# A change to a kernel

A Trainium2 kernel in Tile. Each change is traced through the code before it is run; then its result is given, and at the end why.

## The inputs

From the reference program:

~~~python
kernel_name = 'mk_adaln_d2_jaxref_r8_4f40ed'
~~~

The reference program's inputs, by name, type and shape:

~~~text
L0_attn_x: float32 [16, 512, 128]
L0_attn_w_attn: float32 [128, 384]
L0_attn_w_proj: float32 [128, 128]
L0_ffn_W_r: float32 [128, 128]
L0_ffn_W_k: float32 [128, 128]
L0_ffn_W_v: float32 [128, 128]
L0_ffn_mu_r: float32 [128]
L0_ffn_mu_k: float32 [128]
L0_c: float32 [16, 128]
L0_wmod: float32 [128, 768]
L1_attn_Wq: float32 [128, 128]
L1_attn_Wk: float32 [128, 128]
L1_attn_Wv: float32 [128, 128]
L1_attn_Wg: float32 [128, 128]
L1_attn_Wo: float32 [128, 128]
L1_attn_gn_w: float32 [128]
L1_attn_gn_b: float32 [128]
L1_ffn_Wqkv: float32 [384, 128]
L1_ffn_bqkv: float32 [384]
L1_ffn_Wo: float32 [128, 128]
L1_ffn_bo: float32 [128]
L1_ffn_g1: float32 [128]
L1_ffn_be1: float32 [128]
L1_ffn_g2: float32 [128]
L1_ffn_be2: float32 [128]
L1_ffn_Wg: float32 [8, 128]
L1_ffn_W1: float32 [8, 128, 512]
L1_ffn_b1: float32 [8, 512]
L1_ffn_W2: float32 [8, 512, 128]
L1_ffn_b2: float32 [8, 128]
L1_c: float32 [16, 128]
L1_wmod: float32 [128, 768]
~~~

## The kernel

This version passes the check below. Parts that the changes do not touch are left out, as marked.

~~~python
import math
from contextlib import ExitStack
from itertools import repeat
import numpy as np
import concourse.bass as bass
import concourse.tile as tile
from concourse import mybir
from concourse._compat import with_exitstack
from concourse.masks import make_identity
F32 = mybir.dt.float32
BF16 = mybir.dt.bfloat16
U32, I32 = mybir.dt.uint32, mybir.dt.int32
AF = mybir.ActivationFunctionType
ALU = mybir.AluOpType
AX = mybir.AxisListType
P = 128
B, T, C = 16, 512, 128
NH, HD = 16, 8
MH, MD = 4, 32
NE, DF = 8, 512
NFC = DF // P
NBLK = 16
CH = 32
NCH = T // CH
NG = T // P
NC = P // CH
HV = HD + 1
RG, RH = 4, 4
GRP = 8
DUO = 2 * B
WIDTH = 5
SPACE, SPACE2 = 10.0, 4.0
NX = WIDTH + 1
LATE = 12
LANDING = 4.5
RATE, DELAY = 230.0, 2.2
EARLY = 9
NTILE, NW, NIN, NHID = 7, 5, 6, 3
NBANK = 8
NVAL, NATT = 3, 2
ND = P // DUO
LN_EPS = 1e-5
DEN_EPS = 1e-6
NEG = -1e30
TS = 2 * P
REGION = B * T + TS
SPARE = NE * REGION
ROUTED = [2] * (NBLK // 2 - 1) + [1, 1]
PICKS = [0, 1] + [4] * (NBLK // 2 - 3) + [2, 0]
MOST, MOST_G = max(PICKS), 4 * max(ROUTED)
NPAIR = B * T // TS - sum(PICKS)
NROW = 7
NSLOT = NPAIR + NE - 1
NPART = NPAIR * 2
R_RES, R_X, R_LOG, R_G, R_ID, R_END = np.cumsum([0, C, C, NE, C, 1]).tolist()
E_W1, E_W2, E_B1, E_B2, E_END = np.cumsum([0, DF, DF, NFC, 1]).tolist()
NONE = 1 << 20
V_MUR, V_MUK, V_GNW, V_GNB, V_BQ, V_BK, V_BV, V_BO, V_G1, V_BE1, V_G2, V_BE2 = range(12)
NVEC = 12
NMOD = 7
NGATE = NMOD - 1
# ... lines 62 to 70 left out
) = np.cumsum(
    [
        0, P, RH * HV, RH, CH, NE, P, P, 4 * NBLK, NSLOT, NPART, NE, MOST * NE, MOST * NE, MOST * NE,
        3, 1, 2 * T, 2 * T,
    ]
).tolist()
def constants():
    f32 = np.float32
    c = np.zeros((P, K_END), f32)
    r = np.arange(P)
    c[:, K_BLK : K_BLK + P] = r[:, None] // HD == r[None, :] // HD
    c[:, K_OWN : K_OWN + RH * HV] = r[:, None] % RH == np.arange(RH * HV)[None, :] // HV
    c[:, K_HEAD : K_HEAD + RH] = r[:, None] % RH == np.arange(RH)[None, :]
    c[:, K_CAUSAL : K_CAUSAL + CH] = r[:, None] % CH <= np.arange(CH)[None, :]
    c[:, K_RANK : K_RANK + NE] = NE - np.arange(NE, dtype=f32)
    same = r[:, None] % DUO // B == r[None, :] % DUO // B
    c[:, K_MASK : K_MASK + P] = np.where(same, f32(0.0), f32(NEG))
    time = np.arange(T).reshape(NC, NG, CH).transpose(1, 0, 2).ravel()
    inv_freq = f32(1.0) / f32(10000.0) ** (np.arange(0, HD, 2, dtype=f32) / f32(HD))
    freqs = inv_freq[r % (RH * HD) // RH % (HD // 2)][:, None] * time.astype(f32)[None, :]
    head = r // (RH * HD) * RH + r % RH
    gamma = 1.0 - 2.0 ** (-5.0 - head.astype(np.float64))
    decay = gamma[:, None] ** (time.astype(np.float64) - T // 2)[None, :]
    for a, by in enumerate((decay * HD**-0.5, 1.0 / decay)):
        c[:, K_COS + a * T : K_COS + (a + 1) * T] = np.cos(freqs) * by
        c[:, K_SIN + a * T : K_SIN + (a + 1) * T] = np.sin(freqs) * by
# ... lines 97 to 111 left out
class Chain:
    def __init__(self, steps, ready, rank, of=None):
        self.steps, self.ready, self.rank, self.of = steps, ready, rank, of
        self.next, self.parts, self.ended = "", 0, False
    def start(self, until):
        at = self.ready
        if self.next:
            at = max(at, until.get(self.next[0], 0.0))
        return at, self.next.endswith("-"), self.rank, self.ready
def queued(chains, apart, width, rank=lambda n: n, now=[0.0], side=(), behind=0):
    chains, whole, begin, free = iter(chains), [], 0.0, 0.0
    running = [Chain(steps, 0.0, -1) for steps in side]
# ... lines 124 to 163 left out
def tile_adaln(ctx: ExitStack, tc: tile.TileContext, x, wa, wb, vec, wex, const, out):
    nc = tc.nc
    mm = nc.tensor.matmul
    tt, ts = nc.vector.tensor_tensor, nc.vector.tensor_scalar
    stt = nc.vector.scalar_tensor_tensor
    cp = ctx.enter_context(tc.tile_pool(name="const", bufs=1))
    dp = ctx.enter_context(tc.tile_pool(name="dram", bufs=1, space=bass.MemoryType.DRAM))
    token_rows = dp.tile([B * T, R_LOG], F32, name="token_rows")
    sorted_rows = dp.tile([SPARE + TS, R_END], F32, name="sorted_rows")
    mod_rows = dp.tile([B, NMOD * C], F32, name="mod_rows")
    blocks = ExitStack()
    ap = blocks.enter_context(tc.tile_pool(name="causal", bufs=1))
    wa_sb = ap.tile([P, A_END - A_ATTN], F32, name="wa_sb")
    wa_mod = ap.tile([P, A_ATTN], F32, name="wa_mod")
    trig = ap.tile([P, K_END - K_COS], F32, name="trig")
    vec_sb = cp.tile([P, NVEC], F32, name="vec_sb")
    con = cp.tile([P, K_COS], F32, name="con")
    wb_mod = ap.tile([P, B_Q], F32, name="wb_mod")
    wb_sb = cp.tile([P, B_END - B_Q], F32, name="wb_sb")
    wk = blocks.enter_context(tc.tile_pool(name="work", bufs=1))
    rp = blocks.enter_context(tc.tile_pool(name="rec", bufs=1))
    p1 = blocks.enter_context(tc.tile_pool(name="ps1", bufs=1, space=bass.MemoryType.PSUM))
    def bank_at(n):
        return p1.tile([P, T], F32, tag=f"bank{n}", name="bank")
    def own(b, shape, tag, bufs=1):
        return wk.tile(shape, F32, tag=f"{tag}{b % WIDTH}", name=tag, bufs=bufs)
    def of_set(a, shape, tag):
        return wk.tile(shape, F32, tag=f"{tag}_{a}", name=tag, bufs=1)
    def work(tag, b, bufs=1):
        return own(b, [P, T], tag, bufs)
    free_values, free_sets, now = [], [], [0.0]
    free_banks = list(range(NBANK))
    def taken(free):
        yield ""
        while not free:
            yield "D0.5"
        return free.pop(0)
    held = {}
    def banks(n):
        yield ""
        while len(free_banks) < n:
            yield "D0.5"
        got = []
        for _ in range(n):
            at = free_banks.pop(0)
            t = bank_at(at)
            held[id(t)] = (at, t)
            got.append(t)
        return got
    def bank():
        (t,) = yield from banks(1)
        return t
    def back(*tiles):
        for t in tiles:
            free_banks.append(held.pop(id(t))[0])
    X, here, done = {}, {}, set()
    def loaded(b):
        X[b] = wk.tile([P, NG, C], F32, tag=f"x{b % NX}", name="x", bufs=1)
        nc.sync.dma_start(out=X[b], in_=x[b].rearrange("(g p) c -> p g c", p=P))
    def after(flag):
        yield ""
        while flag not in done:
            yield "D0.5"
    def landed_at(what):
        yield ""
        while what not in here:
            yield "D0.5"
        yield "D%.1f" % max(0.0, here[what] - now[0])
    order = ExitStack()
# ... lines 233 to 247 left out
    def wa_col(at, n=C):
        return wa_sb[:, at - A_ATTN : at - A_ATTN + n]
    def wb_col(at, n=C):
        return wb_sb[:, at - B_Q : at - B_Q + n]
    def wcol(sb, at, n=C):
        return sb[:, at : at + n]
    def v(i):
        return vec_sb[:, i : i + 1]
    def groups(t):
        return t.rearrange("p (g m) -> p g m", m=P)
    blk = wcol(con, K_BLK)
    own_head = wcol(con, K_OWN, RH * HV)
    causal = wcol(con, K_CAUSAL, CH)
    mask = wcol(con, K_MASK)
    mu = vec_sb[:, V_MUR : V_MUK + 1]
    ident = cp.tile([P, P], F32, name="ident")
    lneps = cp.tile([P, 1], F32, name="lneps")
    eps4 = cp.tile([P, NG], F32, name="eps4")
    power = cp.tile([P, NG], F32, name="power")
    avg = cp.tile([P, P], F32, name="avg")
    cen = cp.tile([P, P], F32, name="cen")
    keep = rp.tile([P, RH * HV, NCH], F32, name="keep")
    omu = cp.tile([P, 2], F32, name="omu")
    gain = cp.tile([P, C], F32, name="gain")
    wvt = cp.tile([P, C], F32, name="wvt")
    wv1 = cp.tile([P, C], F32, name="wv1")
    cen_h = cp.tile([P, P], F32, name="cen_h")
    wrot = ap.tile([P, 2, P], F32, name="wrot")
    wend = ap.tile([P, 3, C], F32, name="wend")
    v_heads, v_chunks, states, values, v_rows = [], [], [], [], []
    for n in range(NVAL):
        v_heads.append(rp.tile([P, NCH, RH, RG * HV], F32, name=f"v_heads{n}"))
        v_chunks.append(rp.tile([P, NG, 2, NH * HV], F32, name=f"v_chunks{n}"))
        values.append(rp.tile([P, NG, NH, HV], F32, name=f"values{n}"))
        v_rows.append(dp.tile([CH, NCH, NH * HV], F32, name=f"v_rows{n}"))
    for n in range(NATT):
        states.append(rp.tile([P, RG, RH * HV, NCH], F32, name=f"states{n}"))
    def blanks():
        yield "G1.4"
        make_identity(nc, ident)
        nc.gpsimd.memset(lneps, LN_EPS)
        nc.gpsimd.memset(eps4, LN_EPS)
        nc.gpsimd.memset(power, -0.5)
        yield "G1.8"
        for t in values:
            nc.gpsimd.memset(t, 1.0)
        done.add("values")
        yield "G0.8"
        nc.gpsimd.memset(keep, 1.0)
        nc.gpsimd.memset(keep[:, :, 0:1], 0.0)
        for n in range(NATT):
            yield "G2.0"
            nc.gpsimd.memset(states[n], 0.0)
            free_sets.append(n)
        yield "G0.2"
        nc.gpsimd.memset(avg, 1.0 / C)
    def blank_values():
        for n in range(NVAL):
            yield "V1.1"
            nc.vector.memset(v_chunks[n], 0.0)
            yield "V2.1"
            nc.vector.memset(v_heads[n], 0.0)
            yield from after("values")
            free_values.append(n)
    mods = [cp.tile([P, 6, B], F32, name=f"mod{n}") for n in range(2)]
    mod0, mod1 = mods
    def modulation(n, sb, lands):
        yield "D%.1f" % lands
        yield "A0.3"
        ct = sb[:, 0:B]
        sg = cp.tile([P, B], F32, name=f"mod{n}_sg")
# ... lines 319 to 323 left out
        for i in range(6):
            mm(
                ps[:, i * B : (i + 1) * B],
                lhsT=sb[:, B + i * C : B + (i + 1) * C],
# ... lines 328 to 335 left out
        for i in (1, 4):
            ts(m[:, i, :], m[:, i, :], 1.0, None, ALU.add)
        done.add(f"mod{n}")
        yield "V0.8"
        for i in (2, 5):
            g = m[:, i, :]
            sign = cp.tile([P, B], F32, name=f"mod{n}_s{i}")
            ts(sign, g, 0.0, 2.0, ALU.is_ge, ALU.mult)
            ts(sign, sign, -1.0, None, ALU.add)
            size = cp.tile([P, B], F32, name=f"mod{n}_a{i}")
            stt(size, g, -1.0, g, ALU.mult, ALU.max)
            stt(g, size, 0.25, sign, ALU.max, ALU.mult)
    def gates():
        yield [modulation(0, wa_mod, 4.5), modulation(1, wb_mod, 9.0)]
        yield "V0.6"
        ts(omu, mu, -1.0, 1.0, ALU.mult, ALU.add)
        gbe2 = cp.tile([P, B], F32, name="gbe2")
        ts(gbe2, mod1[:, 5, :], v(V_BE2), None, ALU.mult)
        gg2 = cp.tile([P, B], F32, name="gg2")
        ts(gg2, mod1[:, 5, :], v(V_G2), None, ALU.mult)
        shift = cp.tile([P, B], F32, name="shift")
        ts(shift, mod1[:, 3, :], v(V_BO), None, ALU.add)
        of_entry = (mod0[:, 2], mod0[:, 5], mod1[:, 2], gbe2, mod1[:, 4], shift, gg2)
        got = yield from banks(2)
        yield "P1.6"
        for n, m in enumerate(of_entry):
            nc.tensor.transpose(got[n // 4][0:B, n % 4 * C : (n % 4 + 1) * C], m, ident)
        yield "V1.2"
        mod_sb = of_set(NATT - 1, [P, RG, T], "sc").rearrange("p r t -> p (r t)")[0:B, 0 : NMOD * C]
        for n, ps in enumerate(got):
            at = slice(4 * n * C, min(NMOD, 4 * n + 4) * C)
            nc.vector.tensor_copy(mod_sb[:, at], ps[0:B, 0 : at.stop - at.start])
        back(*got)
        yield "S0.5"
        nc.sync.dma_start(out=mod_rows, in_=mod_sb)
        here["rows"] = now[0] + 2.5
        done.add("omu")
        yield "D20.0"
        for n in range(GRP):
            yield "S0.5"
            nc.sync.dma_start(out=gain[n * B : (n + 1) * B], in_=mod_rows[:, NGATE * C :])
    def end_weights():
        yield "D10.5"
        yield "V0.6"
        nc.vector.tensor_copy(wend[:, 0], wa_col(A_PROJ))
        ts(wend[:, 1], wa_col(A_V), 0.5, None, ALU.mult)
        ts(wend[:, 2], wb_mod[:, B_O : B_O + C], 0.5, None, ALU.mult)
        done.add("wend")
    def turned_weights():
        yield "D20.0"
        yield "V0.9"
        tt(cen, ident, avg, ALU.subtract)
        wrot_v = wrot.rearrange("p a (r d) -> p (a r) d", d=RH * HD)
        wqk = wb_col(B_Q, 2 * C).rearrange("p (n d) -> p n d", d=RH * HD)
        half = RH * HD // 2
        ts(wrot_v[:, :, 0:half], wqk[:, :, half:], -1.0, None, ALU.mult)
        nc.vector.tensor_copy(wrot_v[:, :, half:], wqk[:, :, 0:half])
        ts(cen_h, blk, -1.0 / HD, None, ALU.mult)
        tt(cen_h, cen_h, ident, ALU.add)
        ps = yield from bank()
        yield "P0.4"
        nc.tensor.transpose(ps[:, 0:C], wb_col(B_V), ident)
        yield "V0.3"
        nc.vector.tensor_copy(wvt, ps[:, 0:C])
        yield "P0.5"
        mm(ps[:, C : 2 * C], lhsT=wvt, rhs=cen_h, start=True, stop=True)
        yield "V0.3"
        nc.vector.tensor_copy(wv1, ps[:, C : 2 * C])
        back(ps)
        done.add("turned")
    def apart(group, inst):
        tc.declare_no_dep(inst, group=group, reason="rows of different tokens")
        tc.add_to_no_dep_group(group, inst)
# ... lines 409 to 430 left out
    def turned(xn, b, m, i, dst, parts):
        ps = yield from bank()
        yield "P0.9"
        for g in range(NG):
            nc.tensor.transpose(parts(ps)[:, g], xn[:, g, :], ident)
        yield "A0.8"
        nc.scalar.activation(
            dst, ps, AF.Identity, bias=m[:, i, b : b + 1], scale=m[:, i + 1, b : b + 1]
        )
        back(ps)
    def norm(b, m, i, dst, parts):
        xn = groups(work("q", b))
        yield from normed(b, xn)
        yield from after("mod0" if m is mod0 else "mod1")
        yield from turned(xn, b, m, i, dst, parts)
    by_time = token_rows.rearrange("(g p s) k -> s p g k", s=B, p=P)
    def closing_weights(b, w):
        yield from landed_at("rows")
        yield "S0.6"
        nc.sync.dma_start(
            out=w.rearrange("p n c -> p (n c)"),
            in_=mod_rows[b : b + 1, 0 : NGATE * C].to_broadcast([P, NGATE * C]),
        )
        yield "D4.0"
        yield from after("wend")
        yield "G1.0"
        nc.gpsimd.tensor_tensor(w[:, 0:3], w[:, 0:3], wend, ALU.mult)
        done.add(("w", b))
    def spread(t):
        return t.rearrange("p (g c s) -> p c g s", g=NG, c=NC)
    def at_chunk(ch):
        return ch % NG * NC + ch // NG
    def by_token(ps, src, w):
        for g in range(NG):
            mm(
                groups(ps)[:, g, :],
                lhsT=groups(src)[:, g, :],
                rhs=w,
                start=True,
                stop=True,
            )
    def spread_values(b, h, wv, a):
        vt = values[a]
        here.pop(("chunks", a), None)
        here.pop(("heads", a), None)
        v_ps = yield from bank()
        yield "P1.0"
        by_token(v_ps, h, wv)
        yield "A0.6"
        nc.scalar.copy(
            vt.rearrange("p g n k -> p (g n) k")[:, :, 0:HD],
            v_ps.rearrange("p (n d) -> p n d", d=HD),
        )
        back(v_ps)
        yield Begun([handed_out(a)])
    def handed_out(a):
        vt, vh, vc, vr = values[a], v_heads[a], v_chunks[a], v_rows[a]
        rows = vt.rearrange("p g n k -> p g (n k)")
        yield "S0.6"
        nc.sync.dma_start(
            out=vr.rearrange("s (c g) k -> c s (g k)", c=NC), in_=rows.rearrange("p g k -> p (g k)")
        )
        lands = now[0] + 3.6
        yield "S2.6"
        for c in range(NC):
            at = slice(c * CH, (c + 1) * CH)
            nc.sync.dma_start(out=vc[at, :, c % 2], in_=rows[at])
        here["chunks", a] = now[0] + 5.0
        yield "D%.1f" % max(0.0, lands - now[0] - 2.6)
        yield "S2.6"
        for n in range(RH):
            nc.sync.dma_start(
                out=vh[n * CH : (n + 1) * CH, :, n],
                in_=vr[:, :, n * RG * HV : (n + 1) * RG * HV],
            )
        here["heads", a] = now[0] + 5.0
    def masked(a, k):
        t = of_set(a, [P, NCH, RH, CH], "kh")
        for n in range(RH):
            nc.scalar.activation(
                t[:, :, n, :],
                k.rearrange("p (n s) -> p n s", s=CH),
                AF.Copy,
                scale=con[:, K_HEAD + n : K_HEAD + n + 1],
            )
        return t
    def attended(b, own_values, q, k):
        vh, vc = v_heads[own_values], v_chunks[own_values]
        own_set = yield from taken(free_sets)
        state, o_ps = states[own_set], []
        sc = of_set(own_set, [P, RG, T], "sc")
        def states_before():
            kt_ps = yield from bank()
            yield "P0.7"
            for g in range(NG):
                nc.tensor.transpose(groups(kt_ps)[:, g, :], groups(k)[:, g, :], ident)
            yield "V0.7"
            kt = work("h", b)
            nc.vector.tensor_copy(kt, kt_ps)
            back(kt_ps)
            yield from landed_at(("chunks", own_values))
            d_ps = yield from banks(2)
            for g in range(NG):
                yield "P0.35"
                for r in range(RG):
                    for n in range(2):
                        rows = slice(n * 64, (n + 1) * 64)
                        mm(
                            d_ps[n][r * 32 : (r + 1) * 32, 0 : 2 * NG * RH * HV].rearrange(
                                "p (c g j) -> p c g j", c=2, g=NG
                            )[:, :, g],
                            lhsT=groups(kt)[rows, g, r * 32 : (r + 1) * 32],
                            rhs=vc[rows, g].rearrange("p c (m k) -> p (c m) k", m=RH)[
                                :, :, r * HV : (r + 1) * HV
                            ],
                            start=True,
                            stop=True,
                        )
            added = of_set(own_set, [P, RH * HV, NCH], "added")
            for n in range(2):
                yield "V0.65"
                tt(
                    added.rearrange("p j c -> p c j")[:, n * NCH // 2 : (n + 1) * NCH // 2, :],
                    d_ps[n][:, 0 : 2 * NG * RH * HV].rearrange("p (c j) -> p c j", j=RH * HV),
                    own_head.unsqueeze(1).to_broadcast([P, NCH // 2, RH * HV]),
                    ALU.mult,
                )
            back(*d_ps)
            yield "V1.35"
            nc.vector.tensor_tensor_scan(
                added.rearrange("p j n -> p (j n)"),
                keep.rearrange("p j n -> p (j n)"),
                added.rearrange("p j n -> p (j n)"),
                0.0,
                ALU.mult,
                ALU.add,
            )
            yield [copied(n, added) for n in range(2)]
        def copied(n, sums):
            yield "G1.5" if n else "A1.4"
            for r in range(n, RG, 2):
                rows = slice(r * 32, (r + 1) * 32)
                copy = nc.gpsimd.tensor_copy if n else nc.scalar.copy
                copy(state[rows, r], sums[rows])
        def within_chunks():
            yield "A2.7"
            kh = masked(own_set, k)
            by_block = q.rearrange("p (n s) -> p n s", s=CH)
            past = []
            def causal_only(rr, st_ps):
                yield "V1.3"
                for r, t in enumerate(st_ps):
                    tt(
                        sc[:, 2 * rr + r].rearrange("p (n t) -> p n t", t=CH),
                        t.rearrange("p (n t) -> p n t", t=CH),
                        causal.unsqueeze(1).to_broadcast([P, NCH, CH]),
                        ALU.mult,
                    )
                back(*st_ps)
                yield ""
                past.append(rr)
            for rr in range(2):
                s_ps = yield from banks(2)
                yield "P1.4"
                for n in range(NG):
                    for c in range(NC):
                        for r in range(2):
                            rows = slice((2 * rr + r) * 32, (2 * rr + r + 1) * 32)
                            at = at_chunk(n * NC + c)
                            mm(
                                groups(s_ps[r])[c * CH : (c + 1) * CH, n],
                                lhsT=by_block[rows, at],
                                rhs=kh[rows, at].rearrange("p m s -> p (m s)"),
                                start=True,
                                stop=True,
                            )
                yield "A1.2"
                for r in range(2):
                    nc.scalar.copy(sc[:, 2 * rr + r], s_ps[r])
                back(*s_ps)
                st_ps = yield from banks(2)
                yield "P1.25"
                for r in range(2):
                    for n in range(NG):
                        nc.tensor.transpose(
                            groups(st_ps[r])[:, n], groups(sc[:, 2 * rr + r])[:, n], ident
                        )
                yield Begun([causal_only(rr, st_ps)])
            yield ""
            while not past:
                yield "D0.1"
            yield from landed_at(("heads", own_values))
            o_ps.extend((yield from banks(2)))
            for r in range(RG):
                while len(past) <= r // 2:
                    yield "D0.1"
                yield "P0.45"
                for n in range(2):
                    for c, a in turns:
                        g = 2 * a + n
                        k0 = (n * RG + r) * RH * HV
                        mm(
                            o_ps[a][c * CH : (c + 1) * CH, k0 : k0 + RH * HV],
                            lhsT=groups(sc[:, r])[:, g, c * CH : (c + 1) * CH],
                            rhs=vh[:, g * NC + c, :, r * HV : (r + 1) * HV],
                            start=n == 0 and r == 0,
                            stop=False,
                            skip_group_check=True,
                        )
        turns = [(c, (c + d) % 2) for d in range(2) for c in range(NC)]
        yield [states_before(), within_chunks()]
        for n in range(2):
            yield "P1.2"
            for c, a in turns:
                ch = (2 * a + n) * NC + c
                if ch:
                    mm(
                        o_ps[a][c * CH : (c + 1) * CH, n * NH * HV : (n + 1) * NH * HV],
                        lhsT=q.rearrange("p (n s) -> p n s", s=CH)[:, at_chunk(ch)],
                        rhs=state[:, :, :, ch - 1].rearrange("p r j -> p (r j)"),
                        start=False,
                        stop=n == 1,
                        skip_group_check=True,
                    )
        free_values.append(own_values)
        free_sets.append(own_set)
        return o_ps, [o[:, 0 : 2 * NH * HV].rearrange("p (n k) -> p n k", k=HV) for o in o_ps]
    def closed(b, y, w, finish):
        y_ps = yield from bank()
        yield "P0.7"
        for g in range(NG):
            nc.tensor.transpose(groups(y_ps)[:, g, :], groups(y)[:, g, :], ident)
        yt = work("h", b)
        yield from finish(yt, y_ps)
        yield from after(("w", b))
        pr = yield from bank()
        yield "P1.1"
        by_token(pr, yt, w)
        yield "V0.8"
        xb = X[b].rearrange("p g c -> p (g c)")
        tt(xb, xb, pr, ALU.add)
        back(pr)
    def next_entry(b):
        yield "S0.6"
        loaded(b)
        here["x", b] = now[0] + 4.5
    def linear_attention(b):
        w = own(b, [P, NGATE, C], "gated")
        yield Begun([closing_weights(b, w)] + [next_entry(b + 1)] * (WIDTH <= b < B - 1))
        yield from landed_at(("x", b))
        h = work("h", b)
        yield from norm(b, mod0, 0, h, spread)
        own_values = yield from taken(free_values)
        qk = [work(tag, b) for tag in "qk"]
        def queries_and_keys():
            qk_ps = yield from banks(2)
            yield "P1.9"
            for a in range(2):
                mm(qk_ps[a], lhsT=wa_col(A_ATTN + a * C), rhs=h, start=True, stop=True)
            yield [positive(a, qk_ps[a]) for a in range(2)]
        def positive(a, ps):
            yield "A1.3"
            t = qk[a]
            nc.scalar.activation(t, ps, AF.Relu, scale=-1.0)
            nc.scalar.activation(t, t, AF.Exp, scale=-1.0)
            yield "V0.7"
            stt(t, ps, 0.0, t, ALU.max, ALU.add)
            back(ps)
        yield [
            queries_and_keys(),
            spread_values(b, h, wa_col(A_ATTN + 2 * C), own_values),
        ]
        o_ps, halves = yield from attended(b, own_values, *qk)
        y = work("q", b)
        for a, o in enumerate(halves):
            yield "V1.0"
            rd = own(b, [P, 2 * NH], "rd", bufs=2)
            ts(rd, o[:, :, HD], DEN_EPS, None, ALU.add)
            nc.vector.reciprocal(rd, rd)
            tt(
                y[:, a * 2 * C : (a + 1) * 2 * C].rearrange("p (n d) -> p n d", d=HD),
                o[:, :, 0:HD],
                rd.unsqueeze(2).to_broadcast([P, 2 * NH, HD]),
                ALU.mult,
            )
            back(o_ps[a])
        def finish(yt, y_ps):
            yield "A0.6"
            nc.scalar.copy(yt, y_ps)
            back(y_ps)
        yield from closed(b, y, w[:, 0], finish)
        return w
    def channel_mix(b, w):
        hs = work("h", b)
        yield from norm(b, mod0, 3, hs, groups)
        yield "G1.1"
        late = work("th", b)
        nc.scalar.mul(late[:, 0:1], hs[:, 0:1], -1.0)
        nc.gpsimd.tensor_tensor(late[:, 1:T], hs[:, 0 : T - 1], hs[:, 1:T], ALU.subtract)
        xk, xr = work("k", b), work("q", b)
        yield from after("omu")
        for n, t in ((1, xk), (0, xr)):
# ... lines 733 to 735 left out
        yield "P2.0"
        mm(k_ps, lhsT=wa_col(A_K), rhs=xk, start=True, stop=True)
        by_token(r_ps, xr, wa_col(A_R))
        yield "A1.9"
        th = work("th", b)
        nc.scalar.activation(th, r_ps, AF.Tanh, scale=0.5)
        ka = work("h", b)
        nc.scalar.activation(ka, k_ps, AF.Relu)
        nc.scalar.activation(ka, ka, AF.Square)
        back(r_ps, k_ps)
        vp = yield from bank()
        yield "P1.1"
        by_token(vp, ka, w[:, 1])
        yield "V0.8"
        stt(th, th, 1.0, vp, ALU.add, ALU.mult)
        back(vp)
        yield "G1.3"
        xb = X[b].rearrange("p g c -> p (g c)")
        nc.gpsimd.tensor_tensor(xb, xb, th, ALU.add)
    def retention(b, w):
        yield from after("turned")
        h = work("h", b)
        yield from norm(b, mod1, 0, h, spread)
        own_values = yield from taken(free_values)
        qk = {}
        def summed(a, t, rot):
            yield "G1.3"
            nc.gpsimd.tensor_tensor(t, t, rot, ALU.add)
            qk[a] = t
        def queries_and_keys():
            for a in range(2):
                ps, rot_ps = yield from banks(2)
                yield "P1.9"
                mm(ps, lhsT=wb_col(B_Q + a * C), rhs=h, start=True, stop=True)
                mm(rot_ps, lhsT=wrot[:, a, :], rhs=h, start=True, stop=True)
                yield ""
                while len(qk) < a:
                    yield "D0.1"
                yield "V1.4"
                t, rot = work("qk"[a], b), work("th", b)
                tt(t, ps, wcol(trig, a * T, T), ALU.mult)
                tt(rot, rot_ps, wcol(trig, K_SIN - K_COS + a * T, T), ALU.mult)
                back(ps, rot_ps)
                yield Begun([summed(a, t, rot)]) if a == 0 else [summed(a, t, rot)]
        yield [queries_and_keys(), spread_values(b, h, wv1, own_values)]
        g_ps = yield from bank()
        yield "P1.0"
        mm(
            g_ps.rearrange("p (c g s) -> p c g s", c=NC, g=NG),
            lhsT=wb_col(B_G),
            rhs=spread(h),
            start=True,
            stop=True,
        )
        yield "A0.7"
        gate = work("th", b)
        nc.scalar.activation(gate, g_ps, AF.Tanh, scale=0.5)
        yield "V0.8"
        stt(gate, gate, 1.0, g_ps, ALU.add, ALU.mult)
        back(g_ps)
        o_ps, halves = yield from attended(b, own_values, qk[0], qk[1])
        y = work("q", b)
        def head_norm(a, o):
            yield "A0.4"
            yv = y[:, a * 2 * C : (a + 1) * 2 * C].rearrange("p (n d) -> p n d", d=HD)
            rd = own(b, [P, 2 * NH], "rd", bufs=2)
            nc.scalar.activation(yv, o[:, :, 0:HD], AF.Square)
            yield "V0.4"
            nc.vector.tensor_reduce(rd, yv, AX.X, ALU.add)
            yield "A0.3"
            nc.scalar.activation(rd, rd, AF.Sqrt, bias=lneps, scale=1.0 / HD)
            yield "V0.6"
            nc.vector.reciprocal(rd, rd)
            tt(yv, o[:, :, 0:HD], rd.unsqueeze(2).to_broadcast([P, 2 * NH, HD]), ALU.mult)
            back(o_ps[a])
        yield [head_norm(a, o) for a, o in enumerate(halves)]
        def finish(yt, y_ps):
            yield "A0.8"
            nc.scalar.activation(yt, y_ps, AF.Identity, bias=v(V_GNB), scale=v(V_GNW))
            back(y_ps)
            yield "V0.7"
            tt(yt, yt, gate, ALU.mult)
        yield from closed(b, y, w[:, 2], finish)
    wg = cp.tile([P, NE], F32, name="wg")
    wgc = cp.tile([P, 2, NE], F32, name="wgc")
    tri = cp.tile([P, P], BF16, name="tri")
    ones = cp.tile([P, P], BF16, name="ones")
    CE = C + NE
    w_end = cp.tile([P, 2, CE], F32, name="w_end")
    b_qkv = cp.tile([P, 3], F32, name="b_qkv")
    def router_weights():
        yield "V0.4"
        ts(wg, wb_col(B_GATE, NE), v(V_G1), None, ALU.mult)
        nc.vector.tensor_copy(tri, wcol(con, K_TRI))
        nc.vector.memset(ones, 1.0)
        wg_ps = yield from bank()
        yield "P0.6"
        mm(wg_ps[:, 0:NE], lhsT=cen, rhs=wg, start=True, stop=True)
        mm(
            wg_ps[:, NE : 2 * NE],
            lhsT=v(V_BE1).to_broadcast([P, P]),
            rhs=wb_col(B_GATE, NE),
            start=True,
# ... lines 839 to 847 left out
        wo_ps, bo_ps = yield from banks(2)
        yield "P0.3"
        nc.tensor.transpose(wo_ps[:, 0:C], wb_col(B_O2), ident)
        yield "V0.3"
        nc.vector.tensor_copy(wvt, wo_ps[:, 0:C])
        yield "P1.2"
        mm(wo_ps[:, C:CE], lhsT=wvt, rhs=wgc[:, 0, :], start=True, stop=True)
        for n in range(3):
            mm(
                bo_ps[:, n : n + 1],
                lhsT=wb_col(B_QKV + n * C),
# ... lines 859 to 866 left out
    def blank_rows():
        yield "D60.0"
        blank = con[:, K_NONE + 1 - R_END : K_NONE + 1]
        for e in range(NE + 1):
            yield "S0.7"
            nc.sync.dma_start(
                out=sorted_rows[e * REGION : e * REGION + TS].rearrange("(p a) k -> p a k", a=2),
                in_=blank.unsqueeze(1).to_broadcast([P, 2, R_END]),
            )
            yield "D8.0"
    def both_layers(b):
        w = yield from linear_attention(b)
        yield from channel_mix(b, w)
        yield from retention(b, w)
        yield "G1.3"
        res, xn = work("k", b), groups(work("q", b))
        nc.gpsimd.tensor_tensor(
            groups(res), X[b], w[:, 3].unsqueeze(1).to_broadcast([P, NG, C]), ALU.add
        )
        def residual():
            yield "S0.6"
            nc.sync.dma_start(out=by_time[b, :, :, R_RES:R_X], in_=groups(res))
        def last_norm():
            yield from normed(b, xn)
            for n, op in ((4, ALU.mult), (5, ALU.add)):
                yield "G1.3"
                nc.gpsimd.tensor_tensor(xn, xn, w[:, n : n + 1].to_broadcast([P, NG, C]), op)
            yield "S0.6"
            nc.sync.dma_start(out=by_time[b, :, :, R_X:R_LOG], in_=xn)
        yield [residual(), last_norm()]
        if b == 4:
            yield from router_weights()
    queued(
        (both_layers(b) for b in range(B)),
        repeat(SPACE),
        WIDTH,
        lambda n: min(n, 2 * LATE - n),
        now,
        side=[gates(), blanks(), blank_values(), end_weights(), turned_weights(), blank_rows()],
    )
    order.close()
    blocks.close()
    wk = ctx.enter_context(tc.tile_pool(name="work2", bufs=2))
    tp = ctx.enter_context(tc.tile_pool(name="tiles", bufs=1))
    p1 = ctx.enter_context(tc.tile_pool(name="ps1b", bufs=1, space=bass.MemoryType.PSUM))
    free_banks[:] = range(8)
    free_k, free_att = [0, 1], [0, 1]
    free_tiles, free_w, free_in, free_hid = (list(range(n)) for n in (NTILE, NW, NIN, NHID))
    def work(tag, bufs=2):
        return wk.tile([P, T], F32, tag=tag, name=tag, bufs=bufs)
    def small(shape, tag, dtype=F32, bufs=2):
        return wk.tile(shape, dtype, tag=tag, name=tag, bufs=bufs)
    def table(shape, name, dtype=F32):
        return wk.tile(shape, dtype, name=name, bufs=1)
# ... lines 921 to 932 left out
    for n in range(2):
        t = wk.tile([P, 4 * ND, MH, DUO], F32, name=f"k_own{n}", bufs=1)
        nc.gpsimd.memset(t, 0.0)
        k_own.append(t)
        t = wk.tile([P, 4 * MH, ND, DUO], F32, name=f"att_own{n}", bufs=1)
        nc.vector.memset(t, 0.0)
        att_own.append(t)
    for n in range(NROW):
        t = wk.tile([P, 4, R_END], F32, name=f"rows{n}", bufs=1)
        rows_of.append(t)
    def duos(t):
        return t.rearrange("p (n m) -> p n m", m=DUO)
    def halves(ps):
        return [t[:, 0 : 2 * CE].rearrange("p (g k) -> p g k", k=CE) for t in ps]
    valued = []
    now[0] = 0.0
    busy = [0.0]
    def moved(kb):
        busy[0] = max(busy[0], now[0]) + kb / RATE
        return busy[0] + DELAY
    def wait_until(us):
        return "D%.1f" % max(0.0, us - now[0])
    def attention(i):
        yield ""
        while len(scattered) <= i - NROW:
            yield "D0.5"
        yield wait_until(landed.get(i - NROW, 0.0))
        yield "S0.4"
        row = rows_of[i % NROW]
        nc.sync.dma_start(out=row[:, :, R_RES:R_LOG], in_=by_group[:, 4 * i : 4 * i + 4])
        lands = moved(4 * P * R_LOG / 256)
        if i < NROW:
            yield "G0.9"
            nc.gpsimd.tensor_copy(row[:, :, R_G:R_ID], gain.unsqueeze(1).to_broadcast([P, 4, C]))
        yield ""
        yield wait_until(lands)
# ... lines 969 to 983 left out
        def queries():
            yield "A0.7"
            nc.scalar.activation(q, qk_ps[0], AF.Identity, bias=b_qkv[:, 0:1])
            back(qk_ps[0])
        def keys(odd, step):
            yield step
            for n in range(odd, MH, 2):
                rows = slice(n * MD, (n + 1) * MD)
                src = duos(qk_ps[1])[rows]
                if odd:
                    ts(ko[rows, :, n], src, b_qkv[rows, 1:2], None, ALU.add)
                else:
                    nc.scalar.activation(
                        ko[rows, :, n], src, AF.Identity, bias=b_qkv[rows, 1:2]
                    )
        vt = wk.tile([P, 4, CE], F32, tag="vt", name="vt", bufs=3)
        def values():
            v_ps = yield from banks(2)
            yield "P1.2"
# ... lines 1003 to 1035 left out
        sc = work("sc")
# ... lines 1037 to 1070 left out
        while i not in valued:
# ... lines 1072 to 1086 left out
        nc.scalar.activation(o, ot_ps, AF.Identity, bias=b_qkv[:, 2:3])
# ... lines 1088 to 1136 left out
    def route(k, first, n, eq):
# ... lines 1138 to 1170 left out
        cum = wk.tile([P, NE, ng + 1], F32, tag=f"cum{n}", name="cum", bufs=4)
# ... lines 1172 to 1232 left out
        both = small([P, 2, MOST, MOST * NE], "both")[:, :, 0:npick]
# ... lines 1234 to 1237 left out
        sums = small([P, 2, MOST], "sums")[:, :, 0:npick]
# ... lines 1239 to 1253 left out
        at = next_row[:, 0]
# ... lines 1255 to 1284 left out
        def all_slots(t):
            return t.unsqueeze(1).to_broadcast([P, NSLOT, 2 * NE])
# ... lines 1287 to 1302 left out
        sums = table([P, 3, NSLOT], "slot_sums")
# ... lines 1304 to 1311 left out
        for a, b, n, at in ((0, NPAIR, 2, K_ROW), (NPAIR, NSLOT, 1, K_ROW + 2)):
# ... lines 1313 to 1320 left out
    def expert_tile(picked, at, parts, taken_rows=None):
        n = parts * P
        def part_of(step):
            return step if parts == 2 else step[0] + str(0.6 * float(step[1:]))
# ... lines 1325 to 1327 left out
        row = nc.sync.value_load(picked[0:1, 0, at : at + 1], min_val=0, max_val=SPARE)
        e = nc.sync.value_load(picked[0:1, 1, at : at + 1], min_val=0, max_val=NE - 1)
        w = tp.tile([P, E_END], F32, tag="w", name="w", bufs=NW)
# ... lines 1331 to 1335 left out
        x_in = tp.tile([P, 2, R_END], F32, tag="x_in", name="x_in", bufs=NIN)
# ... lines 1337 to 1349 left out
        y = tp.tile([P, TS], F32, tag="y", name="y", bufs=NTILE)[:, 0:n]
# ... lines 1351 to 1373 left out
        hid += [tp.tile([P, 2 * TS], F32, tag=f"hid{d}", name="hid", bufs=NHID) for d in range(2)]
        yield [half_hidden(d) for d in range(2)]
        o_ps = yield from bank()
# ... lines 1377 to 1395 left out
        st = tp.tile([P, 2, 6], F32, tag="l_st", name="l_st", bufs=NTILE)
        mv = tp.tile([P, 2, 2], F32, tag="l_mv", name="l_mv", bufs=NTILE)
# ... lines 1398 to 1402 left out
        rs = tp.tile([P, 2], F32, tag="l_rs", name="l_rs", bufs=NTILE)[:, 0:parts]
# ... lines 1404 to 1406 left out
        to = tp.tile([P, 2], U32, tag="l_to", name="l_to", bufs=NTILE)[:, 0:parts]
# ... lines 1408 to 1411 left out
        off = tp.tile([P, 2], F32, tag="l_off", name="l_off", bufs=NTILE)[:, 0:parts]
        stt(off, mv[:, 0:parts, 0], -1.0, rs, ALU.mult, ALU.mult)
        yield part_of("A0.95")
        z = tp.tile([P, 2, C], F32, tag="z", name="z", bufs=NTILE)[:, 0:parts]
# ... lines 1416 to 1443 left out
    def last_tiles(upto):
        yield "V9.0"
        picked, taken_rows = slots(upto)
        yield Begun(expert_tile(picked, s, 2 if s < NPAIR else 1, taken_rows) for s in range(NSLOT))
    of_block = [(k, n, sum(ROUTED[:k])) for k, n in enumerate(ROUTED) for _ in range(n)]
    logits = {}
    def attend_and_route(i):
        k, n, first = of_block[i]
        row = yield from attention(i)
        if k not in logits:
            logits[k] = wk.tile([P, MOST_G, NE], F32, tag="logits", name="logits", bufs=4)[:, 0 : 4 * n]
            ready[k] = 0
        at = 4 * (i - first)
        yield from normed_rows(i, row, logits[k][:, at : at + 4])
        ready[k] += 1
        if ready[k] == n:
            yield Begun([route(k, first, n, logits[k])])
    with tc.manual_schedule():
        queued((attend_and_route(i) for i in range(NBLK)), repeat(SPACE2), NROW, now=now, behind=3)
def kernel(**inputs):
# ... lines 1464 to 1466 left out
    def packed(*columns):
        return np.ascontiguousarray(np.concatenate(columns, axis=1))
# ... lines 1469 to 1531 left out
    args = [
        nc.dram_tensor(
# ... lines 1534 to 1537 left out
    args.append(nc.dram_tensor("out_x", (B, T, C), F32, kind="ExternalOutput").ap())
# ... lines 1539 to 1545 left out
~~~

## The check

Each version is built for the chip and then run in the instruction-level simulator with its race detector on. The run must end, and the outputs must be finite and agree with the reference within bounds. A version can fail by a data race, a semaphore race, a deadlock, NaN or inf, wrong values, a read of memory that it has not written, or a refusal by the build. The simulator fills memory that was never written with NaN and refuses most reads of bytes that still belong to an earlier tile. Tile gives a tile its slot at its first write; tiles of one tag take their slots in the order in which the code first writes them, while other ready work may be reordered; a deadlock over slots is found when the kernel is built.

## Change 1, to the kernel above

~~~diff
--- before.py
+++ after.py
@@ -274,14 +274,12 @@
     cen_h = cp.tile([P, P], F32, name="cen_h")
     wrot = ap.tile([P, 2, P], F32, name="wrot")
     wend = ap.tile([P, 3, C], F32, name="wend")
-    v_heads, v_chunks, states, values, v_rows = [], [], [], [], []
+    v_heads, v_chunks, values, v_rows = [], [], [], []
     for n in range(NVAL):
         v_heads.append(rp.tile([P, NCH, RH, RG * HV], F32, name=f"v_heads{n}"))
         v_chunks.append(rp.tile([P, NG, 2, NH * HV], F32, name=f"v_chunks{n}"))
         values.append(rp.tile([P, NG, NH, HV], F32, name=f"values{n}"))
         v_rows.append(dp.tile([CH, NCH, NH * HV], F32, name=f"v_rows{n}"))
-    for n in range(NATT):
-        states.append(rp.tile([P, RG, RH * HV, NCH], F32, name=f"states{n}"))
     def blanks():
         yield "G1.4"
         make_identity(nc, ident)
@@ -295,10 +293,7 @@
         yield "G0.8"
         nc.gpsimd.memset(keep, 1.0)
         nc.gpsimd.memset(keep[:, :, 0:1], 0.0)
-        for n in range(NATT):
-            yield "G2.0"
-            nc.gpsimd.memset(states[n], 0.0)
-            free_sets.append(n)
+        free_sets.extend(range(NATT))
         yield "G0.2"
         nc.gpsimd.memset(avg, 1.0 / C)
     def blank_values():
@@ -517,7 +512,8 @@
     def attended(b, own_values, q, k):
         vh, vc = v_heads[own_values], v_chunks[own_values]
         own_set = yield from taken(free_sets)
-        state, o_ps = states[own_set], []
+        o_ps = []
+        sums = of_set(own_set, [P, RH * HV, NCH], "sums")
         sc = of_set(own_set, [P, RG, T], "sc")
         def states_before():
             kt_ps = yield from bank()
@@ -546,11 +542,10 @@
                             start=True,
                             stop=True,
                         )
-            added = of_set(own_set, [P, RH * HV, NCH], "added")
             for n in range(2):
                 yield "V0.65"
                 tt(
-                    added.rearrange("p j c -> p c j")[:, n * NCH // 2 : (n + 1) * NCH // 2, :],
+                    sums.rearrange("p j c -> p c j")[:, n * NCH // 2 : (n + 1) * NCH // 2, :],
                     d_ps[n][:, 0 : 2 * NG * RH * HV].rearrange("p (c j) -> p c j", j=RH * HV),
                     own_head.unsqueeze(1).to_broadcast([P, NCH // 2, RH * HV]),
                     ALU.mult,
@@ -558,25 +553,17 @@
             back(*d_ps)
             yield "V1.35"
             nc.vector.tensor_tensor_scan(
-                added.rearrange("p j n -> p (j n)"),
+                sums.rearrange("p j n -> p (j n)"),
                 keep.rearrange("p j n -> p (j n)"),
-                added.rearrange("p j n -> p (j n)"),
+                sums.rearrange("p j n -> p (j n)"),
                 0.0,
                 ALU.mult,
                 ALU.add,
             )
-            yield [copied(n, added) for n in range(2)]
-        def copied(n, sums):
-            yield "G1.5" if n else "A1.4"
-            for r in range(n, RG, 2):
-                rows = slice(r * 32, (r + 1) * 32)
-                copy = nc.gpsimd.tensor_copy if n else nc.scalar.copy
-                copy(state[rows, r], sums[rows])
         def within_chunks():
             yield "A2.7"
             kh = masked(own_set, k)
             by_block = q.rearrange("p (n s) -> p n s", s=CH)
-            past = []
             def causal_only(rr, st_ps):
                 yield "V1.3"
                 for r, t in enumerate(st_ps):
@@ -617,44 +604,56 @@
                         )
                 yield Begun([causal_only(rr, st_ps)])
             yield ""
-            while not past:
+            while 0 not in past:
                 yield "D0.1"
             yield from landed_at(("heads", own_values))
             o_ps.extend((yield from banks(2)))
-            for r in range(RG):
-                while len(past) <= r // 2:
-                    yield "D0.1"
-                yield "P0.45"
-                for n in range(2):
-                    for c, a in turns:
-                        g = 2 * a + n
-                        k0 = (n * RG + r) * RH * HV
-                        mm(
-                            o_ps[a][c * CH : (c + 1) * CH, k0 : k0 + RH * HV],
-                            lhsT=groups(sc[:, r])[:, g, c * CH : (c + 1) * CH],
-                            rhs=vh[:, g * NC + c, :, r * HV : (r + 1) * HV],
-                            start=n == 0 and r == 0,
-                            stop=False,
-                            skip_group_check=True,
-                        )
+            yield "P0.9"
+            products(0)
         turns = [(c, (c + d) % 2) for d in range(2) for c in range(NC)]
-        yield [states_before(), within_chunks()]
-        for n in range(2):
-            yield "P1.2"
-            for c, a in turns:
-                ch = (2 * a + n) * NC + c
-                if ch:
+        def out_of(r, g, c):
+            at = (2 * g + r // 2) * RH * HV
+            return o_ps[r % 2][c * CH : (c + 1) * CH, at : at + RH * HV]
+        def products(rr):
+            for g in range(NG):
+                for c, a in turns:
+                    r = 2 * rr + a
                     mm(
-                        o_ps[a][c * CH : (c + 1) * CH, n * NH * HV : (n + 1) * NH * HV],
-                        lhsT=q.rearrange("p (n s) -> p n s", s=CH)[:, at_chunk(ch)],
-                        rhs=state[:, :, :, ch - 1].rearrange("p r j -> p (r j)"),
-                        start=False,
-                        stop=n == 1,
+                        out_of(r, g, c),
+                        lhsT=groups(sc[:, r])[:, g, c * CH : (c + 1) * CH],
+                        rhs=vh[:, g * NC + c, :, r * HV : (r + 1) * HV],
+                        start=rr == 0 and g == 0,
+                        stop=False,
                         skip_group_check=True,
                     )
+        def states(rr):
+            for ch in range(1, NCH):
+                for r in (2 * rr, 2 * rr + 1):
+                    rows = slice(r * 32, (r + 1) * 32)
+                    mm(
+                        out_of(r, ch // NC, ch % NC),
+                        lhsT=q[rows].rearrange("p (n s) -> p n s", s=CH)[:, at_chunk(ch)],
+                        rhs=sums[rows, :, ch - 1],
+                        start=False,
+                        stop=rr == 1,
+                        skip_group_check=True,
+                    )
+        past = []
+        yield [states_before(), within_chunks()]
+        yield "P0.85"
+        states(0)
+        while 1 not in past:
+            yield "D0.1"
+        yield "P1.75"
+        products(1)
+        states(1)
         free_values.append(own_values)
         free_sets.append(own_set)
-        return o_ps, [o[:, 0 : 2 * NH * HV].rearrange("p (n k) -> p n k", k=HV) for o in o_ps]
+        return o_ps, [
+            o[:, 0 : 2 * NH * HV].rearrange("p (n m k) -> p n m k", m=RH, k=HV) for o in o_ps
+        ]
+    def of_half(y, a):
+        return y.rearrange("p (n a m d) -> p a n m d", a=2, m=RH, d=HD)[:, a]
     def closed(b, y, w, finish):
         y_ps = yield from bank()
         yield "P0.7"
@@ -704,13 +703,13 @@
         y = work("q", b)
         for a, o in enumerate(halves):
             yield "V1.0"
-            rd = own(b, [P, 2 * NH], "rd", bufs=2)
-            ts(rd, o[:, :, HD], DEN_EPS, None, ALU.add)
+            rd = own(b, [P, 2 * NH // RH, RH], "rd", bufs=2)
+            ts(rd, o[:, :, :, HD], DEN_EPS, None, ALU.add)
             nc.vector.reciprocal(rd, rd)
             tt(
-                y[:, a * 2 * C : (a + 1) * 2 * C].rearrange("p (n d) -> p n d", d=HD),
-                o[:, :, 0:HD],
-                rd.unsqueeze(2).to_broadcast([P, 2 * NH, HD]),
+                of_half(y, a),
+                o[:, :, :, 0:HD],
+                rd.unsqueeze(3).to_broadcast([P, 2 * NH // RH, RH, HD]),
                 ALU.mult,
             )
             back(o_ps[a])
@@ -797,16 +796,21 @@
         y = work("q", b)
         def head_norm(a, o):
             yield "A0.4"
-            yv = y[:, a * 2 * C : (a + 1) * 2 * C].rearrange("p (n d) -> p n d", d=HD)
-            rd = own(b, [P, 2 * NH], "rd", bufs=2)
-            nc.scalar.activation(yv, o[:, :, 0:HD], AF.Square)
+            yv = of_half(y, a)
+            rd = own(b, [P, 2 * NH // RH, RH], "rd", bufs=2)
+            nc.scalar.activation(yv, o[:, :, :, 0:HD], AF.Square)
             yield "V0.4"
             nc.vector.tensor_reduce(rd, yv, AX.X, ALU.add)
             yield "A0.3"
             nc.scalar.activation(rd, rd, AF.Sqrt, bias=lneps, scale=1.0 / HD)
             yield "V0.6"
             nc.vector.reciprocal(rd, rd)
-            tt(yv, o[:, :, 0:HD], rd.unsqueeze(2).to_broadcast([P, 2 * NH, HD]), ALU.mult)
+            tt(
+                yv,
+                o[:, :, :, 0:HD],
+                rd.unsqueeze(3).to_broadcast([P, 2 * NH // RH, RH, HD]),
+                ALU.mult,
+            )
             back(o_ps[a])
         yield [head_norm(a, o) for a, o in enumerate(halves)]
         def finish(yt, y_ps):
~~~

### Trace

1. Hunks in order.
- Hunk 1 removes the `states` tiles (`[P, RG, 36, 16]`, two of them) from pool `rec`.
- Hunk 2 removes their GpSimd memsets; `free_sets` is filled at once.
- Hunk 3 makes `sums`, tag `sums_{own_set}`, `[128, 36, 16]`, at the top of `attended`.
- Hunk 4 makes `tt` write `sums` in place of `added`.
- Hunk 5 makes the scan run in place on `sums`, removes `copied`, and moves `past` out of `within_chunks`.
- Hunk 6 adds `out_of`, `products(rr)`, `states(rr)` and `of_half`. The output bank becomes `o_ps[r % 2]`, and the state matmuls contract 32 partitions.
- Hunks 7 and 8 make `rd` `[P, 8, 4]` and let the readers use 4-D views of `o` and `y`.

2. First writes of `sums`. The two `tt` calls write chunks 0:8 and 8:16 for all 36 `j` and all 128 partitions before the scan, so every byte is written. The scan already ran in place on `added`, and only the name differs. The tile call comes earlier, but the slot is given at the first write. The tag has `bufs=1` per set, and `free_sets.append(own_set)` follows `states(1)`, the last reader. The next holder of the set therefore writes later in code order, and no slot cycle forms. SBUF shrinks by 2 × 9216 bytes.

3. Removed memsets and copies. The zeros in `state` made the 128-deep contraction block diagonal: `copy(state[rows, r], sums[rows])`. The new matmul reads only `q[rows]` and `sums[rows, :, ch - 1]`, so it needs no zeros. The wait on the copies goes away, and the matmul reads `sums` itself, written by the scan, which is a tracked dependency. `of_set(NATT - 1, ..., "sc")` in `gates` shares tag `sc_1`. Does the earlier `free_sets` let an attention write `sc_1` first? `attended` follows `norm`, which waits for `mod0`. The first attention pops set 0, and set 1 goes to entry 1, about `SPACE` later. With the gates' write first, it is a chain on one tag whose earlier tile is finished without the later one, so it is at most a wait.

4. Columns. `at = (2*g + r//2) * 36`. For g=0, r=0 it is bank 0, columns 0:36. For g=0, r=2 it is bank 0, 36:72. For g=1, r=1 it is bank 1, 72:108. For g=3, r=3 it is bank 1, 252:288. The view takes `2*NH*HV` = 288 columns, so n = 8 = (g, r//2), m = 4, k = 9. All 8 blocks × 4 quadrants × 2 banks are written: `turns` holds each (c, a) once, for each g and rr.

5. The destination. `y` has 512 columns = n·64 + a·32 + m·8 + d. With n = 2g + r//2 and a = r%2 this is g·128 + (r//2)·64 + (r%2)·32 + m·8 + d = g·128 + r·32 + m·8 + d. The old layout was a·256 + (n·16 + r·4 + m)·8 + d with g = 2a + n, which is the same number. The halves interleave but are disjoint, and together they cover `y`. Each operand has three free dimensions. `rd` holds 32 values as before, and `o[:, :, :, HD]` is `[P, 8, 4]`. `tensor_reduce` over X of `[P, 8, 4, 8]` gives `[P, 8, 4]`. The final `tt` has one PSUM input.

6. Written-bits. The Trainium skill, "PSUM — Partial Sum Buffer", states that a first matmul clears the bits of the whole bank in the quadrants it writes, and that a later matmul adds where the bit is set and overwrites where it is clear.
- `start=rr == 0 and g == 0` fires once per (bank a, quadrant c), on the first write there, since r = a when rr = 0.
- `products(0)` with g = 1..3 overwrites the even blocks and sets their bits.
- `states(0)` adds onto the even blocks for ch = 1..15, at g = ch//4, c = ch%4, which matches the old `ch = g*NC + c`.
- `products(1)` finds the odd blocks clear and overwrites them, and `states(1)` adds.
- Chunk 0 gets no state term, as before under `if ch`.
No later start wipes a partial sum. `stop` has no effect on the data.

7. Code order. `o_ps` is filled in `within_chunks` before `products(0)`, and `states(0)` follows the join `yield [states_before(), within_chunks()]`. `past` is bound before that line. `products(1)` waits for `1 in past`, which `causal_only(1)` appends after masking `sc[:, 2]` and `sc[:, 3]`. That generator needs no bank, so holding `o_ps` cannot block it.

8. Row tiles. The state matmul has K = 32 at partitions r·32 and M = 32 at PSUM partition c·32, which is a legal tile position; the score matmuls use the same form. The same PSUM page warns that different row tiles must not write one bank at once, and that a collision arises per bank × quadrant. Tile gives two TensorE instructions queue order only. In `states(0)` the order is (ch1, r0, bank 0), (ch1, r1, bank 1), (ch2, r0, bank 0) and so on. Bank 0 sees only row tile 0 and bank 1 only row tile 1. In `states(1)` bank 0 sees only row tile 2 and bank 1 only row tile 3. Within each call, `o_ps[r % 2]` keeps the row tiles apart.

9. The boundaries. Do row tiles 0 and 2 meet in bank 0? Between `states(0)` and `states(1)` stand the 32 matmuls of `products(1)`, each with K = 128 and so using every row group. The Trainium skill, "TensorE: Matmul & The Clock Gate", states that matmuls start and end in program order and that the overlap is between different row groups. A full-row matmul shares rows with both neighbours, so it separates them. Could Tile move `states(1)` ahead? Each of its matmuls accumulates on bytes that `products(1)` writes first, so at least one full-row matmul precedes any row-tile-2 write. Could the last `states(0)` matmul slip behind? Both write the same PSUM tile with `skip_group_check=True`, and `states(0)` has the earlier priority. Its inputs `sums` and `q` are all ready at once, so when its first matmul can issue, all can. One possible case is `products(1)` ready before the scan ends. Even then the bank tracker keeps same-bank writes in order, which it does by queue order for two TensorE instructions on one tile. That tracking closes the case.

10. Full-row against row-tile writes. `products(0)` ends with (g3, c3, a0), and `states(0)` opens at bank 0, quadrant 1, row tile 0. The full-row matmul includes rows 0:32, so these are not disjoint row tiles. The readers on ScalarE and VectorE depend on the bank's last matmul, and `back(o_ps[a])` follows them. `queued` and `normed` are partly left out, and the verdict does not rest on them.

11. Weighing. No fault is certain. The layout, the first writes and the written-bits all close with printed lines. The riskiest new access is the row-tiled write `out_of(r, ch // NC, ch % NC)`. It is closed by `o_ps[r % 2]` and by `products(1)` standing between the two `states` calls. A bank conflict at that boundary ranks first among residual risks, and a builder refusal of the 4-D views ranks second. The version should pass.

Verdict before the run: it passes the check (chance of passing: 77 in 100).

### Result

The version failed with a data race.

~~~text
PsumBankConflict: PSUM bank conflict (core 0): PE WRITE(bank_623) and the earlier PE WRITE(bank_623) both use PSUM bank 4, partitions 32-63, and nothing orders them: the earlier instruction is PE instruction #276 and engine PE is only synchronized with PE instructions through #199. PSUM collision: two Tensor Engine matmuls from different row tiles (stationary operands at SBUF partitions 0 and 64, tiling mode 32x32) write the same PSUM bank quadrant (partitions 32-63 and 32-63) without ordering. The PE array runs different row tiles of one tiling mode concurrently; on trn2 this is NRT error 1004 (PSUM_COLLISION) at 4 or more fp32 columns per matmul and silently wrong sums at 1-2 columns.
Prior Instruction I-708 :  PE Matmult out=[dt.float32@bank_623_set+16600:[[512, 32], [1, 36]]] in=[dt.float32@sums_324_set+12:[[576, 32], [16, 36]], dt.float32@q_248_set+224:[[512, 32], [1, 32]]] start_tensor_calc=False stop_tensor_calc=False tile_size=(32, 32) tile_position=(0, 32) 
Current Instruction I-765 :  PE Matmult out=[dt.float32@bank_623_set+16420:[[512, 32], [1, 36]]] in=[dt.float32@sums_324_set+36864:[[576, 32], [16, 36]], dt.float32@q_248_set+32896:[[512, 32], [1, 32]]] start_tensor_calc=False stop_tensor_calc=True tile_size=(32, 32) tile_position=(64, 32) 
~~~

## Trying a fix

The message names two matmuls on bank 4, partitions 32-63. I-708 (PE #276) reads `sums` at offset 12 and writes column 216: `states(0)`, ch=13, r=0, row tile 0. I-765 reads `sums` at 36864 = 64·576 and writes column 36: `states(1)`, ch=1, r=2, row tile 64. Both use `o_ps[r % 2]`, bank 0 of the pair, quadrant 1. The `products(1)` matmuls between them give queue order only, and PE is synchronized only through #199. The changed `return o_ps[r % 2]...`, with 32-row state matmuls, set it off; r=1 and r=3 share the other bank likewise. A repair must give each row tile its own bank. Taking two more banks after `states(0)` does so without restoring the copies, and every reader must follow four banks.

~~~diff
--- before.py
+++ after.py
@@ -613,6 +613,6 @@
         turns = [(c, (c + d) % 2) for d in range(2) for c in range(NC)]
         def out_of(r, g, c):
-            at = (2 * g + r // 2) * RH * HV
-            return o_ps[r % 2][c * CH : (c + 1) * CH, at : at + RH * HV]
+            at = g * RH * HV
+            return o_ps[r][c * CH : (c + 1) * CH, at : at + RH * HV]
         def products(rr):
             for g in range(NG):
@@ -623,5 +623,5 @@
                         lhsT=groups(sc[:, r])[:, g, c * CH : (c + 1) * CH],
                         rhs=vh[:, g * NC + c, :, r * HV : (r + 1) * HV],
-                        start=rr == 0 and g == 0,
+                        start=g == 0,
                         stop=False,
                         skip_group_check=True,
@@ -636,5 +636,5 @@
                         rhs=sums[rows, :, ch - 1],
                         start=False,
-                        stop=rr == 1,
+                        stop=True,
                         skip_group_check=True,
                     )
@@ -645,4 +645,5 @@
         while 1 not in past:
             yield "D0.1"
+        o_ps.extend((yield from banks(2)))
         yield "P1.75"
         products(1)
@@ -651,8 +652,8 @@
         free_sets.append(own_set)
         return o_ps, [
-            o[:, 0 : 2 * NH * HV].rearrange("p (n m k) -> p n m k", m=RH, k=HV) for o in o_ps
+            o[:, 0 : NG * RH * HV].rearrange("p (n m k) -> p n m k", m=RH, k=HV) for o in o_ps
         ]
     def of_half(y, a):
-        return y.rearrange("p (n a m d) -> p a n m d", a=2, m=RH, d=HD)[:, a]
+        return y.rearrange("p (n a m d) -> p a n m d", a=RG, m=RH, d=HD)[:, a]
     def closed(b, y, w, finish):
         y_ps = yield from bank()
@@ -704,5 +705,5 @@
         for a, o in enumerate(halves):
             yield "V1.0"
-            rd = own(b, [P, 2 * NH // RH, RH], "rd", bufs=2)
+            rd = own(b, [P, NG, RH], "rdr", bufs=RG)
             ts(rd, o[:, :, :, HD], DEN_EPS, None, ALU.add)
             nc.vector.reciprocal(rd, rd)
@@ -710,5 +711,5 @@
                 of_half(y, a),
                 o[:, :, :, 0:HD],
-                rd.unsqueeze(3).to_broadcast([P, 2 * NH // RH, RH, HD]),
+                rd.unsqueeze(3).to_broadcast([P, NG, RH, HD]),
                 ALU.mult,
             )
@@ -798,5 +799,5 @@
             yield "A0.4"
             yv = of_half(y, a)
-            rd = own(b, [P, 2 * NH // RH, RH], "rd", bufs=2)
+            rd = own(b, [P, NG, RH], "rdr", bufs=RG)
             nc.scalar.activation(yv, o[:, :, :, 0:HD], AF.Square)
             yield "V0.4"
@@ -809,5 +810,5 @@
                 yv,
                 o[:, :, :, 0:HD],
-                rd.unsqueeze(3).to_broadcast([P, 2 * NH // RH, RH, HD]),
+                rd.unsqueeze(3).to_broadcast([P, NG, RH, HD]),
                 ALU.mult,
             )
~~~

Bank r now receives only row tile r beside full-row products, and each quadrant starts once at g=0. Four reads of 16 by 8 values cover the 512 columns of `y`. Four live `rd` tiles get four slots, well within the space the change freed. The risk is bank supply: two sets waiting hold only four of eight banks, and finished attentions need none, so no cycle appears. Left-out scheduling code and a hidden later conflict remain the chief doubts. Chance of passing: 83 in 100.

The patched version passed the check.

The pass confirms that separate banks remove the conflict. The patch cures the fault and keeps the change's removal of `states` and `copied`; it was not run on a chip. It gives up two more PSUM banks per attention, which `products(1)` now waits for. "A repair must give each row tile its own bank" is too strong: a semaphore chain between the two `states` calls would order the writes as well. No hunk was tested alone.

## Why change 1 failed

The Trainium skill, "PSUM — Partial Sum Buffer", gives the rule that decides the case: software must synchronize different row tiles that write one bank, and an overlap in one quadrant raises error 1004 from 4 columns up. In the kernel before the change the state matmul contracted all 128 partitions, and `d_ps[n]` and `s_ps[r]` gave each row tile its own bank. Whether 32 intervening full-row matmuls would prevent the overlap on a chip was not run.

The trace in hindsight. Step 9 asked the right question and closed it wrongly: "A full-row matmul shares rows with both neighbours, so it separates them." The page that step 9 names gives start and end in program order, which allows overlap. It ties the row-group condition to LDWEIGHTS, and it shows column tiles of the same rows running together.

"That tracking closes the case" relied on queue order, which step 8 had named as all that Tile gives two TensorE instructions. The "earlier priority" of `states(0)` could give no more than that order. The printed code had no other engine touching `o_ps` between `states(0)` and `states(1)`, and the two writes use disjoint columns. Step 11 repeated the false closure.

The second risk, a refusal of the 4-D views, did not occur: the version built, and the patched version keeps such views in `of_half` and in what `attended` returns.

To carry over. When a change makes matmuls of different row tiles of one tiling mode write one PSUM bank and quadrant, look for a semaphore chain between them, such as another engine's read of that bank, or give each row tile its own bank. Queue order and intervening full-row matmuls do not satisfy the check.
